# Retimed opening of the masked-linear and gated-FFN kernel: first two product sets, third and fourth token tiles, mask staging and first hidden-activation reload

A Trainium2 kernel in Tile, reviewed for correctness before it was run.

## The reference

~~~python
import numpy as np
import jax
import jax.numpy as jnp
def _softmax(x, axis=-1):
    return jax.nn.softmax(x, axis=axis)
def _gelu(x):
    return jax.nn.gelu(x, approximate=True)
def _silu(x):
    return jax.nn.silu(x)
def _sigmoid(x):
    return jax.nn.sigmoid(x)
def _layernorm(x, axis=-1, eps=1e-05):
    m = jnp.mean(x, axis=axis, keepdims=True)
    v = jnp.var(x, axis=axis, keepdims=True)
    return (x - m) / jnp.sqrt(v + eps)
def _scatter_add(tgt, idx, src, axis=0):
    return tgt.at[idx].add(src)
def _segment_sum(src, seg, n):
    return jax.ops.segment_sum(src, seg, n)
kernel_name = 'mk_recurrent_d1_jaxref_r8_570c44'
def setup_inputs(seed: int=0):
    np.random.seed(seed)
    _w = jnp.asarray
    def _L0_attn_setup():
        import jax, jax.numpy as jnp
        import numpy as np
        BLOCK_H = 32
        BLOCK_W = 32
        N_FEAT = 512
        K_FEAT = 512
        key = jax.random.key(seed)
        k1, k2, k3 = jax.random.split(key, 3)
        data = jax.random.normal(k1, (4, 128, K_FEAT), dtype=jnp.float32)
        weight = jax.random.normal(k2, (N_FEAT, K_FEAT), dtype=jnp.float32) * 0.02
        nb, kb = (N_FEAT // BLOCK_H, K_FEAT // BLOCK_W)
        block_pattern = jax.random.randint(k3, (nb, kb), 0, 2, dtype=jnp.int32)
        mask = jnp.repeat(jnp.repeat(block_pattern, BLOCK_H, axis=0), BLOCK_W, axis=1)
        return {'data': data, 'weight': weight, 'mask': mask}
    _L0_attn_in = _L0_attn_setup()
    def _L0_ffn_setup():
        import jax, jax.numpy as jnp
        import numpy as np
        RMS_EPS = 1e-05
        key = jax.random.key(seed)
        k1, k2, k3, k4 = jax.random.split(key, 4)
        B, S, H, I = (1, 256, 512, 1792)
        x = jax.random.normal(k1, (B, S, H), dtype=jnp.float32)
        ln_w = jnp.ones((H,), dtype=jnp.float32)
        gate_w = jax.random.normal(k2, (I, H), dtype=jnp.float32) * 0.02
        up_w = jax.random.normal(k3, (I, H), dtype=jnp.float32) * 0.02
        down_w = jax.random.normal(k4, (H, I), dtype=jnp.float32) * 0.02
        return {'x': x, 'ln_w': ln_w, 'gate_w': gate_w, 'up_w': up_w, 'down_w': down_w}
    _L0_ffn_in = _L0_ffn_setup()
    _d = {'L0_attn_data': _L0_attn_in['data'], 'L0_attn_weight': _L0_attn_in['weight'], 'L0_attn_mask': _L0_attn_in['mask'], 'L0_ffn_ln_w': _L0_ffn_in['ln_w'], 'L0_ffn_gate_w': _L0_ffn_in['gate_w'], 'L0_ffn_up_w': _L0_ffn_in['up_w'], 'L0_ffn_down_w': _L0_ffn_in['down_w']}
    _x0 = _d['L0_attn_data']
    _d['L0_attn_data'] = jax.random.normal(jax.random.fold_in(jax.random.key(seed), 1), (2, 1024, 512), dtype=_x0.dtype)
    del _x0
    return _d
def reference(L0_attn_data, L0_attn_weight, L0_attn_mask, L0_ffn_ln_w, L0_ffn_gate_w, L0_ffn_up_w, L0_ffn_down_w):
    def _L0_attn_ref(data, weight, mask):
        import jax, jax.numpy as jnp
        import numpy as np
        BLOCK_H = 32
        BLOCK_W = 32
        N_FEAT = 512
        K_FEAT = 512
        N, K = weight.shape
        nb, kb = (N // BLOCK_H, K // BLOCK_W)
        block_mask = mask.reshape(nb, BLOCK_H, kb, BLOCK_W).astype(jnp.float32).sum(axis=(1, 3)) > 0
        elem_mask = jnp.repeat(jnp.repeat(block_mask, BLOCK_H, axis=0), BLOCK_W, axis=1)
        w_masked = weight * elem_mask.astype(weight.dtype)
        out = jnp.einsum('bsk,nk->bsn', data, w_masked)
        return out
    def _L0_ffn_ref(x, ln_w, gate_w, up_w, down_w):
        import jax, jax.numpy as jnp
        import numpy as np
        RMS_EPS = 1e-05
        var = jnp.mean(jnp.square(x), axis=-1, keepdims=True)
        nx = x * jax.lax.rsqrt(var + RMS_EPS) * ln_w
        g = jnp.einsum('bsh,ih->bsi', nx, gate_w)
        u = jnp.einsum('bsh,ih->bsi', nx, up_w)
        return jnp.einsum('bsi,hi->bsh', jax.nn.silu(g) * u, down_w)
    x = L0_attn_data
    xn = _layernorm(x, axis=-1)
    s = _L0_attn_ref(xn, L0_attn_weight, L0_attn_mask)
    g = _silu(_L0_ffn_ref(xn, L0_ffn_ln_w, L0_ffn_gate_w, L0_ffn_up_w, L0_ffn_down_w))
    x = x + s * g
    return x
~~~

## The kernel before

This version passed the check below.

~~~python
from contextlib import ExitStack
import concourse.bass as bass
import concourse.tile as tile
from concourse import mybir
from concourse.masks import make_identity
from concourse._compat import with_exitstack
F32 = mybir.dt.float32
I32 = mybir.dt.int32
AF = mybir.ActivationFunctionType
ALU = mybir.AluOpType
AX = mybir.AxisListType
P = 128
W = 512
BLK = 32
EPS = 1e-5
OUTER = (1, 2, 6, 5, 7, 3, 4)
@with_exitstack
def tile_masked_linear_gated_ffn(
    ctx: ExitStack,
    tc: tile.TileContext,
    x: bass.AP,
    x_t: bass.AP,
    ln_w: bass.AP,
    gu: bass.AP,
    wm: bass.AP,
    mask: bass.AP,
    down: bass.AP,
    out_t: bass.AP,
):
    nc = tc.nc
    NT, H = x.shape
    KC = H // P
    G = gu.shape[0]
    NTT = NT // W
    TT = W // P
    assert KC == 4 and NTT == 4
    h_dram = tc.dram_tile([7, G, 2, P, W], F32, name="h_dram")
    s_dram = tc.dram_tile([KC, NTT, P, W], F32, name="s_dram")
    rms_dram = tc.dram_tile([NT], F32, name="rms_dram")
    acc_dram = tc.dram_tile([G + 1, P, 4, W], F32, name="acc_dram")
    dw_dram = tc.dram_tile([4, P, G, 256], F32, name="dw_dram")
    const = ctx.enter_context(tc.tile_pool(name="const", bufs=1))
    small = ctx.enter_context(tc.tile_pool(name="small", bufs=2))
    big = ctx.enter_context(tc.tile_pool(name="big", bufs=1))
    ps = ctx.enter_context(tc.tile_pool(name="ps", bufs=1, space=bass.MemoryType.PSUM))
    HD = {1: 0, 2: 1, 3: 2, 5: 3, 6: 4, 7: 5, 4: 6}
    events = []
    EARLY = {}
    def at(pos, fn, *args):
        events.append((pos, len(events), fn, args))
    RINGS = (("B1", 7), ("B2", 7), ("B6", 7), ("B5", 7), ("B7", 7), ("B3", 7), ("B4", 7),
             ("acc", 8), ("v5", 9), ("vc", 4), ("s5", 2), ("s2", 2),
             ("a1", 6), ("free", 3), ("q", 5), ("s", 4), ("c1", 4), ("tmp", 6))
    mem = big.tile([P, sum(n for _, n in RINGS), W], F32, tag="mem", name="mem")
    ring, first_slot = {}, {}
    for tag, n in RINGS:
        first_slot[tag] = sum(m for _, m in ring.values())
        ring[tag] = [0, n]
    F = first_slot
    def slot(tag, name=None):
        i, n = ring[tag]
        ring[tag][0] += 1
        return mem[:, first_slot[tag] + i % n, :]
    def slots(i, n):
        return mem[:, i : i + n, :]
    PSB = {"X": 3, "Y": 2, "Z": 1, "V": 2}
    def bank(tag, name):
        return ps.tile([P, W], F32, tag=tag, name=name, bufs=PSB[tag])
    def add(eng, o, a, b, op=ALU.add):
        eng.tensor_tensor(o, a, b, op)
    dve, pool, act = nc.vector, nc.gpsimd, nc.scalar
    lnw_sb = const.tile([P, KC], F32, tag="lnw", name="lnw_sb")
    ident = const.tile([P, P], F32, tag="ident", name="ident")
    blockones = const.tile([P, P], F32, tag="blockones", name="blockones")
    keep = const.tile([P, 4, 16], F32, tag="keep", name="keep")
    def constants():
        make_identity(nc, ident)
        nc.gpsimd.memset(blockones, 0.0)
        for b in range(P // BLK):
            nc.gpsimd.memset(blockones[b * BLK : (b + 1) * BLK, b * BLK : (b + 1) * BLK], 1.0)
    xt, raw, stat = {}, {}, {}
    agg = small.tile([P, NTT, TT, 2], F32, tag="agg", name="agg", bufs=1)
    rms = small.tile([P, NTT, TT], F32, tag="rms", name="rms", bufs=1)
    def load_x(t):
        for i in range(TT):
            xt[t, i] = mem[:, first_slot[("B6", "vc", "v5", "B4")[t]] + i, :]
            eng = nc.scalar if t == 0 and i >= 2 else nc.sync
            eng.dma_start(xt[t, i], x[(t * TT + i) * P : (t * TT + i + 1) * P, :])
    def stats(t, i):
        st = small.tile([P, 6], F32, tag="st", name=f"st_{t}_{i}")
        nc.vector.bn_stats(st, xt[t, i])
        nc.vector.bn_aggr(agg[:, t, i, :], st)
    def factors(t):
        scl = small.tile([P, TT], F32, tag="scl", name=f"scl_{t}")
        nb = small.tile([P, TT], F32, tag="nb", name=f"nb_{t}")
        stat[t] = (scl, nb)
        def last():
            nc.vector.reciprocal(scl, scl)
            nc.vector.scalar_tensor_tensor(nb, agg[:, t, :, 0], -1.0, scl, ALU.mult, ALU.mult)
        return [lambda: nc.vector.tensor_scalar(scl, agg[:, t, :, 1], 1.0 + EPS, EPS * EPS, ALU.mult, ALU.add),
                lambda: nc.scalar.activation(scl, scl, AF.Sqrt), last]
    def normalise(t, i, eng):
        scl, nb = stat[t]
        if eng is dve:
            nc.vector.tensor_scalar(xt[t, i], xt[t, i], scl[:, i : i + 1], nb[:, i : i + 1], ALU.mult, ALU.add)
            return
        nc.scalar.activation(xt[t, i], xt[t, i], AF.Identity, bias=nb[:, i : i + 1], scale=scl[:, i : i + 1])
    pt = {}
    def transpose(t, c, i, tag):
        if (t, c) not in pt:
            pt[t, c] = bank(tag, f"pt_{t}_{c}")
        nc.tensor.transpose(pt[t, c][:, i * P : (i + 1) * P], xt[t, i][:, c * P : (c + 1) * P], ident)
    def evacuate(t, c, eng):
        K, k, Hh, n = c // 2, c % 2, t // 2, t % 2
        tag = {(0, 0): "B1", (1, 0): "B2", (1, 1): "B3"}[K, Hh]
        r = slot("tmp" if (k, n) == (0, 1) else tag, f"raw_{c}_{t}")
        if eng is act:
            nc.scalar.copy(r, pt[t, c])
        else:
            nc.vector.tensor_copy(r, pt[t, c])
        raw[c, t] = r
    def rms_factor():
        def first():
            nc.vector.tensor_scalar_add(rms, agg[:, :, :, 1], EPS)
            nc.vector.reciprocal(rms, rms)
            nc.vector.tensor_mul(rms, agg[:, :, :, 1], rms)
            nc.vector.tensor_scalar_add(rms, rms, EPS)
        return [first, lambda: nc.scalar.activation(rms, rms, AF.Sqrt)]
    def rms_store():
        b = bank("V", "rms_rows")
        nc.tensor.transpose(b[: NTT * TT, :P], rms.rearrange("p t i -> p (t i)"), ident)
        rows = small.tile([NTT * TT, P], F32, tag="rms_rows", name="rms_rows", bufs=1)
        nc.vector.tensor_copy(rows, b[: NTT * TT, :P])
        nc.sync.dma_start(rms_dram.rearrange("(i p) -> i p", p=P), rows)
    rms_bc = {}
    def rms_rows(t):
        rms_bc[t] = mem[:, F["a1"] + t, :]
        nc.sync.dma_start(rms_bc[t], rms_dram[t * W : (t + 1) * W].unsqueeze(0).to_broadcast([P, W]))
    bblk, bop = {}, {}
    def outer_b(q, k, n, eng):
        B = lambda K, H_: pt[2 + n, k] if (K, H_) == (0, 1) else raw[2 * K + k, 2 * H_ + n]
        if q in (1, 2, 3):
            bblk[q, k, n] = B(*{1: (0, 0), 2: (1, 0), 3: (1, 1)}[q])
            return
        o = mem[:, F["free"], :] if (q, k, n) == (4, 0, 1) else slot("tmp" if (k, n) == (0, 1) else f"B{q}")
        a, b = {
            5: lambda: (B(0, 1), B(0, 0)),
            6: lambda: (B(1, 1), bblk[5, k, n]),
            7: lambda: (B(1, 1), B(0, 1)),
            4: lambda: (B(1, 0), bblk[6, k, n]),
        }[q]()
        add(eng, o, a, b, ALU.subtract)
        bblk[q, k, n] = o
    def inner_b(q, m, eng):
        b11, b12, b21, b22 = (bblk.get((q, k, n)) for k in (0, 1) for n in (0, 1))
        if q in (1, 2):
            b11, b21, b22 = (raw.get((2 * (q - 1) + k, n)) for k, n in ((0, 0), (1, 0), (1, 1)))
        o = slot(f"B{q}", f"t{q}_{m}")
        if q in (1, 2):
            b12 = pt[1, 2 * (q - 1)]
            if m == 6:
                b22 = pt[1, 2 * (q - 1) + 1]
        a, b = {
            5: lambda: (b12, b11),
            6: lambda: (b22, bop[q, 5]),
            7: lambda: (b22, b12),
            4: lambda: (b21, bop[q, 6]),
        }[m]()
        add(eng, o, a, b, ALU.subtract)
        bop[q, m] = o
    def operand(q, m):
        if m in (1, 2, 3):
            k, n = {1: (0, 0), 2: (1, 0), 3: (1, 1)}[m]
            if q in (1, 2, 3):
                K, Hh = {1: (0, 0), 2: (1, 0), 3: (1, 1)}[q]
                return raw[2 * K + k, 2 * Hh + n]
            return bblk[q, k, n]
        return bop[q, m]
    BLOCKS = (6, 5, 7, 3, 4)
    aq, aop, wblk = {}, {}, {}
    def w_slots(g):
        return (F["s"], F["s"] + 5) if g % 2 else (F["q"], F["a1"] + 4)
    def load_a(g, K):
        aq[g, 0, K] = mem[:, F["a1"] + 2 * (g % 3) + K, :]
        nc.sync.dma_start(aq[g, 0, K], gu[g, 0, K] if g < G else wm[0, K])
    def scaled(o, a, g, K, eng=act):
        if g == G:
            if o is not a:
                nc.scalar.copy(o, a)
            return
        for c in range(2):
            cols, w = slice(c * 256, (c + 1) * 256), lnw_sb[:, 2 * K + c : 2 * K + c + 1]
            if eng is pool:
                nc.gpsimd.tensor_scalar(o[:, cols], a[:, cols], w, None, ALU.mult)
            else:
                nc.scalar.mul(o[:, cols], a[:, cols], w)
    def scale_a(g, K, eng=act):
        scaled(aq[g, 0, K], aq[g, 0, K], g, K, eng)
    def load_block(g):
        i, _ = w_slots(g)
        wblk[g] = [mem[:, i + k, :] for k in range(5)]
        for k, (R, K) in ((1, (1, 0)), (4, (1, 1)), (0, (0, 0)), (3, (0, 1))):
            nc.sync.dma_start(wblk[g][k], gu[g, R, K] if g < G else wm[R, K])
    def outer_a(g):
        b = wblk[g]
        v = {}
        def in_bank(k, K):
            v[k] = bank("V", f"a{k}_{g}")
            scaled(v[k], b[k], g, K)
        return [lambda: scaled(b[2], b[1], g, 0), lambda: scaled(b[4], b[4], g, 1), lambda: in_bank(1, 0),
                lambda: in_bank(0, 0), lambda: add(dve, b[1], v[1], b[4]),
                lambda: add(dve, b[2], v[0], b[2], ALU.subtract), lambda: add(dve, b[0], b[1], v[0], ALU.subtract),
                lambda: in_bank(3, 1), lambda: add(dve, b[3], v[3], b[0], ALU.subtract)]
    mrows = {}
    def load_mask(R, K):
        mrows[R, K] = mem[:, F["v5"] + 2 * R + K, :].bitcast(I32)
        nc.sync.dma_start(mrows[R, K], mask[R, K])
    mask_sums = small.tile([P, 4, 16], F32, tag="mask_sums", name="mask_sums", bufs=1)
    def mask_rows(R, K):
        nc.vector.tensor_reduce(mask_sums[:, 2 * R + K, :], mrows[R, K].rearrange("p (b j) -> p b j", j=BLK), AX.X, ALU.add)
    def mask_blocks():
        pm = bank("V", "pm")
        nc.tensor.matmul(pm[:, :64], blockones, mask_sums.rearrange("p a b -> p (a b)"), start=True, stop=True)
        nc.vector.tensor_scalar(keep.rearrange("p a b -> p (a b)"), pm[:, :64], 0.0, None, ALU.is_gt)
    def mask_a(v, R, K):
        v = v.rearrange("p (b j) -> p b j", j=BLK)
        k = keep[:, 2 * R + K, :].unsqueeze(2).to_broadcast([P, 16, BLK])
        nc.gpsimd.tensor_tensor(v, v, k, ALU.mult)
    def inner_a(g, part, k0=0, n=2):
        if part == 1:
            i, si, qs = F["a1"] + 2 * (g % 3), F["s"] + 2 * (g % 2), (1, 2)
        else:
            i, si, qs = *w_slots(g), BLOCKS
        a, s = slots(i + k0, n), slots(si + k0, n)
        a11, a21, a12, a22 = (a[:, :, k * P : (k + 1) * P] for k in range(4))
        s1, s2, s3, s4 = (s[:, :, k * P : (k + 1) * P] for k in range(4))
        for k in range(n):
            aop[g, qs[k0 + k]] = {1: a11[:, k], 2: a12[:, k], 3: s4[:, k], 4: a22[:, k],
                                  5: s1[:, k], 6: s2[:, k], 7: s3[:, k]}
        return [lambda: add(pool, s1, a21, a22), lambda: add(pool, s2, s1, a11, ALU.subtract),
                lambda: add(pool, s4, a12, s2, ALU.subtract), lambda: add(pool, s3, a11, a21, ALU.subtract)]
    def weights(g, q, m):
        if q < 3 and m in (1, 2, 4):
            return aq[g, 0, q - 1][:, {1: 0, 2: 2, 4: 3}[m] * P :][:, :P]
        return aop[g, q][m]
    def instance(j, g, q, prior, dest, after):
        st = {}
        seeded = j > 0
        def mm(m, tag, key, first):
            if first and key not in st:
                st[key] = bank(tag, f"{key}_{j}")
            nc.tensor.matmul(st[key], weights(g, q, m), operand(q, m), start=first and not (key == "z" and seeded),
                             stop=True, skip_group_check=True)
        def seed():
            if seeded:
                st["z"] = bank("Z", f"z_{j}")
                nc.scalar.copy(st["z"], st["x"])
            else:
                st["s1"] = slot("s2", f"s1_{j}")
                nc.scalar.copy(st["s1"], st["x"])
        def snap(key, name, i):
            s = st[name] = slot(name, f"{name}_{j}")
            if prior is None:
                nc.scalar.copy(s, st[key])
            else:
                add(dve, s, st[key], prior(i))
        def total(key, name, i):
            if key == "z" and not seeded:
                name = "s1"
            if name:
                add(dve, dest(i), st[key], st[name])
            elif prior is None:
                nc.scalar.copy(dest(i), st[key])
            else:
                add(dve, dest(i), st[key], prior(i))
        at(EARLY.get((j, 0), 7 * j + 1), seed)
        for off, m, tag, first, snapshot, out in (
            (0, 1, "X", True, None, None),
            (2, 5, "Y", True, ("s5", 3), None),
            (3, 2, "Z", True, None, (None, 0)),
            (4, 6, "X", False, ("s2", 1), None),
            (6, 3, "Y", False, None, ("s2", 1)),
            (8, 7, "X", False, None, ("s5", 3)),
            (12, 4, "X", False, None, (None, 2)),
        ):
            key, pos = tag.lower(), 7 * j + off
            at(EARLY.get((j, m), pos), mm, m, tag, key, first)
            if snapshot:
                at(pos + 1, snap, key, *snapshot)
            elif out:
                pos += 2.3 if prior is None and m == 2 and seeded else 1
                at(pos, total, key, *out)
                after(out[1], pos)
    def group(g, where):
        def tiles(i):
            return lambda k: mem[:, i + k, :]
        acc, v5, c1 = tiles(F["acc"] + 4 * (g % 2)), tiles(F["v5"] + 4 * (g % 2)), tiles(F["c1"] if g % 2 else F["vc"])
        vc = tiles(F["tmp"] + 2 if g % 2 else F["vc"])
        h11 = tiles(F["a1"])
        gate = {}
        def silu(key, t):
            gate[key] = bank("V", f"gate_{g}_{key[2]}")
            nc.scalar.activation(gate[key], t(), AF.Silu)
        hs, hpos = {}, {}
        def h_out(key, a, b, n):
            nc.vector.tensor_mul(a(), gate[key], b())
            hs[key] = a()
            q = {(0, 0): 1, (1, 0): 2, (1, 1): 3}.get(key[:2])
            if q:
                nc.sync.dma_start(h_dram[HD[q], g, n], a())
        def done(R, Hh, tiles):
            ready = {}
            def after(i, pos):
                r, n = divmod(i, 2)
                if g == G:
                    at(pos + 1, lambda: nc.sync.dma_start(s_dram[2 * R + r, 2 * Hh + n], tiles(i)))
                    return
                ready[i] = pos
                if n in ready and n + 2 in ready:
                    key = (R, Hh, n)
                    p = max(ready[n] + 1.2, ready[n + 2] - 0.5, SILU)
                    at(p, silu, key, lambda: tiles(n))
                    hpos[key] = max(p, ready[n + 2]) + 1.3
                    at(hpos[key], h_out, key, lambda: tiles(n), lambda: tiles(n + 2), n)
            return after
        def summed(dst, src, into, then=None, engines=(pool,) * 4):
            def after(i, pos):
                at(pos + 1.2, lambda: add(engines[i], into(i), dst(i), src(i)))
                if then:
                    then(i, pos + 3.2)
            return after
        nothing = lambda i, pos: None
        setup = {
            1: (None, acc, nothing),
            2: (acc, c1, done(0, 0, c1)),
            6: (acc, acc, nothing),
            5: (None, v5, summed(v5, acc, vc)),
            7: (acc, acc, summed(v5, acc, v5, done(1, 1, v5), (dve, dve, pool, pool) if g < G else (pool,) * 4)),
            3: (vc, vc, done(0, 1, vc)),
            4: (acc, acc, done(1, 0, acc)),
        }
        for q in setup:
            instance(where[g, q], g, q, *setup[q])
        def h_sum(q, n, tile_of, a, b):
            o = hs[q, n] = tile_of()
            add(pool, o, hs[a + (n,)], hs[b + (n,)], ALU.subtract)
            nc.sync.dma_start(h_dram[HD[q], g, n], o)
        sums, rest = slots(F["acc"] + 4 * (g % 2), 4), 7 * where[g, BLOCKS[0]]
        at(7 * where[g, 1] + 15, lambda: nc.sync.dma_start(acc_dram[g], sums))
        at(rest - (14 if g else 6), lambda: nc.sync.dma_start(sums, acc_dram[g]))
        if g < G:
            def again():
                nc.sync.dma_start(slots(F["a1"], 2), h_dram[HD[1], g].rearrange("n p w -> p n w"))
                hs.update({(0, 0, n): h11(n) for n in range(2)})
            at(rest + 24, again)
            pos = 0
            for n in (1, 0):
                for q, t, i, a, b in ((5, vc, n + 2, (0, 1), (0, 0)), (7, v5, n + 2, (1, 1), (0, 1)),
                                      (6, vc, n, (1, 1), (5,))):
                    pos = max(pos, hpos[0, 1, n], hpos[1, 1, n]) + 1.45
                    at(pos, h_sum, q, n, lambda t=t, i=i: t(i), a, b)
            for n in (1, 0):
                pos = max(pos, hpos[1, 0, n]) + 1.45
                at(pos, h_sum, 4, n, lambda n=n: acc(n + 2), (1, 0), (6,))
    K3 = G // 2
    assert G == 2 * K3 + 1
    dq, ds, dh, dt = {}, {}, {}, {}
    def quad_d(i):
        return slots(i, 4).rearrange("p s w -> p (s w)")[:, : G * 256].rearrange("p (f w) -> p f w", w=256)
    def load_d(q, i):
        dq[q] = quad_d(i)
        src = {1: (0, 0), 2: (0, 1), 4: (1, 1)}.get(q)
        nc.sync.dma_start(dq[q], down[src] if src else dw_dram[(6, 3, 7, 5).index(q)])
    def outer_d(f):
        a = slots(F["a1"] + 2, 2).rearrange("p s w -> p (s w)").rearrange("p (b w) -> p b w", w=256)
        o = mem[:, F["v5"] + 8, :].rearrange("p (b w) -> p b w", w=256)
        (a11, a12, a21, a22), (s3, s1) = (a[:, b] for b in range(4)), (o[:, b] for b in range(2))
        def load():
            for b in range(4):
                nc.sync.dma_start(a[:, b], down[b // 2, b % 2, :, f])
        def store():
            nc.sync.dma_start(dw_dram[0:2, :, f].rearrange("b p w -> p b w"), a[:, 0:2])
            nc.sync.dma_start(dw_dram[2:4, :, f].rearrange("b p w -> p b w"), o)
        v = {}
        def in_bank():
            v[0] = bank("V", f"down_{f}").rearrange("p (b w) -> p b w", w=256)
            nc.scalar.copy(v[0], a[:, 0::2])
        return [load, in_bank, lambda: add(dve, s3, v[0][:, 0], a21, ALU.subtract), lambda: add(dve, s1, v[0][:, 1], a22),
                lambda: add(dve, a11, s1, v[0][:, 0], ALU.subtract), lambda: add(pool, a12, a12, a11, ALU.subtract), store]
    def inner_d(q, i):
        s = slots(i, 3).rearrange("p s w -> p (s w)").rearrange("p (m k w) -> p m k w", m=4, k=K3)
        a11, a21, a12, a22 = (dq[q][:, k : k + K3, r : r + P] for k in (0, K3) for r in (0, P))
        ds[q] = {5: s[:, 0], 6: s[:, 1], 3: s[:, 2], 7: s[:, 3], 1: a11, 2: a12, 4: a22}
        return [lambda: add(pool, s[:, 0], a21, a22), lambda: add(pool, s[:, 1], s[:, 0], a11, ALU.subtract),
                lambda: add(pool, s[:, 2], a12, s[:, 1], ALU.subtract), lambda: add(pool, s[:, 3], a11, a21, ALU.subtract)]
    def load_h(q, i, part):
        n, f0, f1 = part
        if n == 0 and f0 == 0:
            dh[q] = slots(i, 2 * G).rearrange("p (n f) w -> p n f w", n=2)
        nc.sync.dma_start(dh[q][:, n, f0:f1, :], h_dram[HD[q], f0:f1, n].rearrange("f p w -> p f w"))
    def inner_h(q, m, i):
        b11, b12, b21, b22 = (dh[q][:, n, k : k + K3, :] for k in (0, K3) for n in (0, 1))
        t = dt[q, m] = slots(i, K3)
        a, b = {5: lambda: (b12, b11), 6: lambda: (b22, dt[q, 5]),
                7: lambda: (b22, b12), 4: lambda: (b21, dt[q, 6])}[m]()
        add(dve, t, a, b, ALU.subtract)
    def first_h(q, k, i5, i7):
        st = {}
        def in_bank():
            st[0] = bank("V", f"h_{k}")
            nc.scalar.copy(st[0], dh[q][:, 1, k, :])
        def sums():
            for m, i in ((5, i5), (7, i7)):
                dt.setdefault((q, m), slots(i, K3))
            add(dve, dt[q, 5][:, k, :], st[0], dh[q][:, 0, k, :], ALU.subtract)
            add(dve, dt[q, 7][:, k, :], dh[q][:, 1, K3 + k, :], st[0], ALU.subtract)
        return in_bank, sums
    fin, at_later = {}, []
    def load_final(R, Hh, i, slot_s, slot_x):
        r, n = divmod(i, 2)
        t, m = 2 * Hh + n, 2 * R + r
        fin[m, t] = mem[:, slot_s, :], mem[:, slot_x, :]
        nc.sync.dma_start(fin[m, t][0], s_dram[m, t])
        s_tile = fin[m, t][0]
        at_later.append(lambda: nc.gpsimd.tensor_tensor(s_tile, s_tile, rms_bc[t], ALU.mult))
        nc.sync.dma_start(fin[m, t][1], x_t[m * P : (m + 1) * P, t * W : (t + 1) * W])
    def finish(R, Hh, i, y, pos, eng, part=slice(0, W), source=None):
        r, n = divmod(i, 2)
        t, m = 2 * Hh + n, 2 * R + r
        b = {}
        def silu():
            b[0] = bank("V", f"silu_{m}_{t}")
            nc.scalar.activation(b[0][:, part], y[:, part] if source is None else source(), AF.Silu)
        def last():
            add(eng, y[:, part], y[:, part], fin[m, t][1][:, part])
            nc.sync.dma_start(out_t[m * P : (m + 1) * P, t * W : (t + 1) * W][:, part], y[:, part])
        at(pos, silu)
        at(pos + 1.2, lambda: nc.vector.tensor_mul(y[:, part], b[0][:, part], fin[m, t][0][:, part]))
        at(pos + 2.2, last)
    def down_instance(o, q, where_, prior, dest, after):
        st = {}
        def mm(k, key, w, b, first):
            if first and key not in st:
                st[key] = bank(key[0].upper(), f"d{key}_{q}")
            nc.tensor.matmul(st[key], w(), b(), start=first and key != "z", stop=True, skip_group_check=True)
        last_set, parts = q == DOWN[-1], (slice(0, W // 2), slice(W // 2, 3 * W // 4), slice(3 * W // 4, W))
        def last_four(products):
            four = [(lambda k=k: ds[q][4][:, k, :], lambda k=k: dt[q, 4][:, k, :]) for k in range(K3)]
            four.append((lambda: dq[q][:, G - 1, P :], lambda: dh[q][:, 0, G - 1, :]))
            for part in parts:
                for w, b in four:
                    def one(w=w, b=b, part=part):
                        nc.tensor.matmul(st[part.start][:, part], w(), b()[:, part], start=False, stop=True,
                                         skip_group_check=True)
                    products.append((one, (part.stop - part.start) / W))
        def base_of_last():
            for part, tag in zip(parts, "XXY"):
                st[part.start] = bank(tag, f"part_{part.start}")
                add(dve, st[part.start][:, part], st["x"][:, part], prior(2)[:, part])
        products = []
        for m, key in ((1, "x"), (5, "y"), (6, "x"), (2, "z"), (None, "z"), (None, "v"), (7, "x"), (3, "y"), (None, "y"),
                       (4, "x"), (None, "x")):
            if m is None:
                r, n = {"z": (0, 0), "v": (1, 1), "y": (0, 1), "x": (1, 0)}[key]
                products.append((key, lambda r=r: dq[q][:, G - 1, r * P : (r + 1) * P],
                                 lambda n=n: dh[q][:, n, G - 1, :], key == "v"))
                continue
            if last_set and m == 4:
                last_four(products)
                break
            for k in range(K3):
                b = {1: lambda k=k: dh[q][:, 0, k, :], 2: lambda k=k: dh[q][:, 0, K3 + k, :],
                     3: lambda k=k: dh[q][:, 1, K3 + k, :]}.get(m, lambda k=k, m=m: dt[q, m][:, k, :])
                products.append((key, lambda k=k, m=m: ds[q][m][:, k, :], b, k == 0 and m in (1, 5)))
        assert len(products) == (33 if last_set else 25)
        pos = where_(21)
        for k, p in enumerate(products):
            if callable(p[0]):
                at(pos, p[0])
                pos += p[1]
            else:
                at(where_(k), mm, k, *p)
        def seed():
            st["z"] = bank("Z", f"dz_{q}")
            nc.scalar.copy(st["z"], st["x"])
        def snap(key, name, i):
            s = st[name] = slot(name)
            if prior is None:
                nc.scalar.copy(s, st[key])
            else:
                add(dve, s, st[key], prior(i))
        def total(key, i, name):
            if name:
                add(dve, dest(i), st[key], st[name])
            elif prior is None:
                nc.scalar.copy(dest(i), st[key])
            else:
                add(dve, dest(i), st[key], prior(i))
        at(where_(3), seed)
        at(where_(6), snap, "y", "s5", 3)
        at(where_(9), snap, "x", "s2", 1)
        at(where_(14), lambda: add(dve, st["s5"], st["v"], st["s5"]))
        for k, key, i, name in ((13, "z", 0, None), (17, "x", 3, "s5"), (21, "y", 1, "s2"), (25, "x", 2, None)):
            if last_set and k == 25:
                break
            at(where_(k), total, key, i, name)
            after(i, where_(k))
        if last_set:
            at(where_(17) + 0.1, base_of_last)
            for part, pos in zip(parts, (where_(23), where_(24), where_(25))):
                finish(1, 0, 2, yacc(2), pos, dve, part, lambda part=part: st[part.start][:, part])
    QUADS = ((0, 0), (1, 0), (0, 1), (1, 1))
    order = [(g, q) for g in range(G + 1) for q in (1, 2)]
    order += [(g, q) for g in range(G + 1) for q in BLOCKS]
    where = {gq: j for j, gq in enumerate(order)}
    N = len(order)
    END = 7 * N
    T = lambda us: (us - 14.9) / 0.86
    EARLY.update({(0, 1): T(11.5), (0, 0): T(12.6), (1, 1): T(12.7), (0, 2): T(12.8)})
    SILU = 26.2
    at(T(-10), load_x, 0)
    at(T(-10), lambda: nc.sync.dma_start(lnw_sb, ln_w))
    for K in range(2):
        at(T(-10), load_a, 0, K)
    at(T(-10), load_x, 1)
    for K in range(2):
        at(T(-10), load_a, 1, K)
    at(T(-10), load_x, 2)
    for K in range(2):
        at(T(-10), load_a, 2, K)
    at(T(-10), load_x, 3)
    at(T(-10), constants)
    def plan(pos, step, todo):
        for i, fn in enumerate(todo):
            at(pos + step * i, fn)
    def warm(n, b):
        for _ in range(n):
            nc.tensor.matmul(b[:, :P], ident, ident, start=True, stop=True, skip_group_check=True)
    at(T(1.4), lambda: warm(30, bank("V", "idle")))
    for t, p, step in ((0, T(8.2), 0), (1, T(13.4), 0), (2, 14.5, 1.3), (3, 22.0, 1.3)):
        plan(p, step, factors(t))
    for i in range(TT):
        half = act if i < 2 else dve
        at(T(4.5 + 0.85 * i), stats, 0, i)
        at(T(9.0 + 0.7 * (i % 2)), normalise, 0, i, half)
        at(T(10.1 + 0.8 * i), stats, 1, i)
        at(T(14.2 + 0.7 * (i % 2)), normalise, 1, i, half)
        for c in range(KC):
            at(T((10.2, 10.6, 11.0, 11.8)[c] + 0.1 * i), transpose, 0, c, (2, 3, 0, 1)[i], "XYYX"[c])
            at(T(15.3 + 0.4 * c + 0.1 * i), transpose, 1, c, (2, 3, 0, 1)[i], "XVVY"[c])
    at(T(6.0), scale_a, 0, 0, pool)
    at(T(8.2), scale_a, 0, 1, pool)
    for c in range(KC):
        at(T((10.7, 11.3, 11.9, 14.0)[c]), evacuate, 0, c, act)
        at((5.6, T(16.0), 6.0, 3.14)[c], evacuate, 1, c, act)
    for us, q, m in ((15.9, 1, 5), (16.6, 1, 6), (17.2, 1, 7), (17.8, 2, 5), (18.4, 1, 4), (19.0, 2, 6),
                     (19.6, 2, 7), (20.3, 2, 4)):
        at(T(us), inner_b, q, m, dve)
    for q in (1, 2):
        for k in (0, 1):
            for n in (0, 1):
                at(8, outer_b, q, k, n, None)
    at(T(16.4), scale_a, 1, 0)
    at(5.2, scale_a, 1, 1)
    for i in range(TT):
        at(9.6 + 1.2 * i, stats, 2, i)
        at(17.2 + 1.3 * i, stats, 3, i)
        at((30.2, 37.0, 40.9, 44.0)[i], normalise, 2, i, act)
        at(26.5 + 2.4 * i, normalise, 3, i, dve)
    plan(22.2, 1.3, rms_factor())
    for t, p0 in ((3, 37.5), (2, 51.5)):
        n = t % 2
        for k, c in enumerate((2, 3, 0, 1)):
            for i in range(TT):
                at(p0 + 2 * k + 0.01 * i, transpose, t, c, i, "V")
            if c >= 2:
                at(p0 + 2 * k + 1.2, evacuate, t, c, act)
            else:
                at(p0 + 2 * k + 1.2, outer_b, 5, c, n, dve)
                at(p0 + 2 * k + 1.21, outer_b, 7, c, n, dve)
    for k in (0, 1):
        for n in (0, 1):
            at(58, outer_b, 3, k, n, None)
    for n, p0 in ((1, 46), (0, 60)):
        for k in (0, 1):
            at(p0 + 1.5 * k, outer_b, 6, k, n, dve)
            at(p0 + 2.2 + 1.7 * k + (16 if n == 1 else 4), outer_b, 4, k, n, pool)
    for q, p in ((6, 63), (5, 70), (7, 78), (4, 90), (3, 113)):
        for off, m, eng in ((0, 5, dve), (3, 6, dve), (5.5, 7, pool), (7.5, 4, pool)):
            at(p + off, inner_b, q, m, eng)
    todo = {}
    for g in range(G + 1):
        p, rest = 7 * where[g, 1], 7 * where[g, BLOCKS[0]]
        for K in range(2):
            if g > 2:
                at(p - 22, load_a, g, K)
            if g == G:
                at(p - (10.4, 7.3)[K], lambda K=K: mask_a(aq[G, 0, K], 0, K))
            elif g > 1:
                at(p - (10.4, 7.3)[K], scale_a, g, K)
        if g:
            plan(p - 7, 1, inner_a(g, 1))
        else:
            plan(T(7.4), 0, inner_a(0, 1, 0, 1))
            plan(T(10.0), 0, inner_a(0, 1, 1, 1))
        at(rest - 29, load_block, g)
        def block_sums(g=g):
            for k, fn in enumerate(outer_a(g)):
                todo[g, k] = fn
        at(rest - 20, block_sums)
        if g == G:
            for k, (R, K) in ((1, (1, 0)), (4, (1, 1)), (0, (0, 0)), (3, (0, 1))):
                at(rest - 20.5, lambda k=k, R=R, K=K: mask_a(wblk[G][k], R, K))
        for k, off in enumerate((-19.9, -19.3, -18.1, -17, -15.95, -15.94, -15.93, -15.3, -13.95)):
            at(rest + off, lambda g=g, k=k: todo[g, k]())
        plan(rest - 13, 2.5, inner_a(g, 2, 0, 5))
    for f in range(G):
        for off, fn in zip((8, 24.6, 26.05, 26.06, 26.07, 27.5, 30), outer_d(f)):
            at(7 * where[f, BLOCKS[0]] + off, fn)
    for i, (R, K) in enumerate(QUADS):
        at(62, load_mask, R, K)
        at(68 + 1.5 * i, mask_rows, R, K)
    at(79.5, mask_blocks)
    at(120, rms_store)
    for t in range(NTT):
        at(END + 13, rms_rows, t)
    for g in range(G + 1):
        group(g, where)
    taken = {p for p, _, fn, _ in events if fn.__name__ == "mm"}
    free = [p for p in range(END, END + 25 * 7 + 20) if p not in taken]
    DOWN = (1, 2, 6, 5, 7, 3, 4)
    def D(o):
        return lambda k: free[25 * o + k] if 25 * o + k < 25 * len(DOWN) else free[25 * o + k - 1] + 1
    H0, H1 = F["B1"], F["B6"]
    TS = [F["B7"] + K3 * k for k in range(5)]
    first_t = {5: F["q"] - 1, 7: F["vc"], 6: F["a1"], 4: TS[1]}
    b11, b12, b21, b22, e0, e1 = (0, 0, K3), (1, 0, K3), (0, K3, 2 * K3), (1, K3, 2 * K3), (0, G - 1, G), (1, G - 1, G)
    QD, later = (F["a1"] + 4, F["acc"], F["s"] + 5), {}
    for o, q in enumerate(DOWN):
        if o == 0:
            parts = [(p, 7 * where[4, 6] + 4 * k) for k, p in enumerate((b11, b12, b22, b21, e0, e1))]
        elif o == 1:
            parts = [(p, END - 22 + 7 * p[0]) for p in (b11, b21, e0, b12, b22, e1)]
        else:
            d = D(o - 2)
            parts = [(b11, d(4)), (b12, d(4) + 0.1), (b21, d(14)), (b22, d(21)), (e0, d(25) + 1), (e1, d(25) + 1.1)]
        for part, pos in parts:
            at(pos, load_h, q, (H0, H1)[o % 2], part)
        for k, m in enumerate((5, 6, 7, 4)):
            if o:
                at(D(o - 1)((3, 8, 12, 18)[k]) + 0.3, inner_h, q, m, TS[(4 * o + k + 3) % 5])
            elif m in (6, 4):
                at(END + {6: -1.95, 4: 7.5}[m], inner_h, q, m, first_t[m])
        if o == 0:
            for k in range(K3):
                in_bank, sums = first_h(q, k, first_t[5], first_t[7])
                at(END - 24.4 + 7 * k, in_bank)
                at(END - 22.95 + 7 * k, sums)
        at((END - 29.8, END - 14, END + 7)[o] if o < 3 else D(o - 2)(4), load_d, q, QD[o % 3])
        def weight_sums(q=q, i=F["q"] + 2 - 3 * (o % 2), o=o):
            for k, fn in enumerate(inner_d(q, i)):
                later[o, k] = fn
        for k in range(4):
            pos = END + (-6, -4.8, 2, 4)[k] if o == 0 else D(o - 1)(10) + 2.5 * k
            if k == 0:
                at(pos, weight_sums)
            at(pos, lambda o=o, k=k: later[o, k]())
    YACC, YV5, YC = F["v5"], F["v5"] + 4, F["vc"]
    yacc, yv5, yc = (lambda i, f=f: mem[:, f + i, :] for f in (YACC, YV5, YC))
    fin_slots = tuple(range(F["acc"] + 4, F["acc"] + 8)), tuple(range(F["tmp"] + 2, F["tmp"] + 6))
    for (R, Hh), pos in (((0, 0), [D(0)(16)] * 4), ((1, 1), [D(2)(8)] * 4),
                         ((0, 1), [D(4)(20), D(4)(24), D(5)(3), D(5)(7)]),
                         ((1, 0), [D(5)(18), D(5)(22), D(6)(1), D(6)(5)])):
        for i, p in zip((0, 3, 1, 2), pos):
            at(p, load_final, R, Hh, i, fin_slots[0][i], fin_slots[1][i])
            at(p + 9, lambda: at_later.pop(0)())
    def finishing(R, Hh, y, lag, eng):
        return lambda i, pos: finish(R, Hh, i, y(i), pos + lag, eng)
    def y_sum(into, lag, then=None):
        def after(i, pos):
            at(pos + 1.2, lambda: add(pool, into(i), yv5(i), yacc(i)))
            if then:
                then(i, pos + lag)
        return after
    setup = {
        1: (None, yacc, lambda i, pos: None),
        2: (yacc, yc, finishing(0, 0, yc, 1.2, pool)),
        6: (yacc, yacc, lambda i, pos: None),
        5: (None, yv5, y_sum(yc, 0)),
        7: (yacc, yacc, y_sum(yv5, 3.2, finishing(1, 1, yv5, 0, pool))),
        3: (yc, yc, finishing(0, 1, yc, 1.2, pool)),
        4: (yacc, yacc, finishing(1, 0, yacc, 1.2, dve)),
    }
    for o, q in enumerate(DOWN):
        down_instance(o, q, D(o), *setup[q])
    with tc.manual_schedule():
        for _, _, fn, args in sorted(events, key=lambda e: e[:2]):
            fn(*args)
def kernel(**inputs):
    import numpy as np
    import concourse.bacc as bacc
    from concourse.bass_utils import run_bass_kernel_spmd
    def a(name):
        return np.asarray(inputs[name])
    x = a("L0_attn_data")
    B, S, H = x.shape
    KC = H // P
    G = a("L0_ffn_gate_w").shape[0] // P // 2
    def quads(m):
        return m.reshape(2, 2, P, 2, 2, P).transpose(0, 3, 5, 4, 1, 2).reshape(2, 2, P, 4 * P)
    def gate_up(m):
        return m.reshape(2, G, P, 2, 2, P).transpose(1, 0, 3, 5, 4, 2)[:, :, :, :, :, None, :]
    gu = np.concatenate([gate_up(a("L0_ffn_gate_w")), gate_up(a("L0_ffn_up_w"))], axis=5)
    down = a("L0_ffn_down_w").reshape(2, 2, P, 2, G, P)
    laid = {
        "x": x.reshape(B * S, H),
        "x_t": x.reshape(B * S, H).T,
        "ln_w": a("L0_ffn_ln_w").reshape(KC, P).T,
        "gu": gu.reshape(G, 2, 2, P, 4 * P),
        "wm": quads(a("L0_attn_weight")),
        "mask": quads(a("L0_attn_mask")),
        "down": down.transpose(0, 3, 5, 4, 1, 2).reshape(2, 2, P, G, 2 * P),
    }
    nc = bacc.Bacc("TRN2", target_bir_lowering=False, num_devices=1)
    arrays, args = {}, []
    for name, m in laid.items():
        m = np.ascontiguousarray(m)
        arrays[f"in_{name}"] = m
        args.append(
            nc.dram_tensor(f"in_{name}", m.shape, mybir.dt.from_np(m.dtype), kind="ExternalInput").ap()
        )
    args.append(nc.dram_tensor("out_0", (H, B * S), F32, kind="ExternalOutput").ap())
    with tile.TileContext(nc) as tc:
        tile_masked_linear_gated_ffn(tc, *args)
    r = run_bass_kernel_spmd(nc, [arrays], core_ids=[0])
    return r.results[0]["out_0"].T.reshape(B, S, H)
~~~

## The change

The change fills the TensorE gaps at the start of the kernel. The second product set issues its second product as soon as its operand is evacuated, in a Y bank of its own, and its first partial sum goes through an SBUF slot that already carries the prior total. Statistics, normalisation and transposes of token tiles 2 and 3 move later, and two operand differences go to GpSimd. The mask rows are staged in the `q` slots, because tile 2 now stays longer in `v5`. The hidden activations for the first down-projection set are loaded in pieces spread over the block phase.

~~~diff
--- before.py
+++ after.py
@@ -212,9 +212,9 @@
                 lambda: add(dve, b[2], v[0], b[2], ALU.subtract), lambda: add(dve, b[0], b[1], v[0], ALU.subtract),
                 lambda: in_bank(3, 1), lambda: add(dve, b[3], v[3], b[0], ALU.subtract)]
     mrows = {}
     def load_mask(R, K):
-        mrows[R, K] = mem[:, F["v5"] + 2 * R + K, :].bitcast(I32)
+        mrows[R, K] = mem[:, F["q"] + 2 * R + K, :].bitcast(I32)
         nc.sync.dma_start(mrows[R, K], mask[R, K])
     mask_sums = small.tile([P, 4, 16], F32, tag="mask_sums", name="mask_sums", bufs=1)
     def mask_rows(R, K):
         nc.vector.tensor_reduce(mask_sums[:, 2 * R + K, :], mrows[R, K].rearrange("p (b j) -> p b j", j=BLK), AX.X, ALU.add)
@@ -244,21 +244,24 @@
             return aq[g, 0, q - 1][:, {1: 0, 2: 2, 4: 3}[m] * P :][:, :P]
         return aop[g, q][m]
     def instance(j, g, q, prior, dest, after):
         st = {}
-        seeded = j > 0
+        seeded = j > 1
         def mm(m, tag, key, first):
             if first and key not in st:
-                st[key] = bank(tag, f"{key}_{j}")
+                st[key] = bank("Y" if key == "z" and j == 1 else tag, f"{key}_{j}")
             nc.tensor.matmul(st[key], weights(g, q, m), operand(q, m), start=first and not (key == "z" and seeded),
                              stop=True, skip_group_check=True)
         def seed():
             if seeded:
                 st["z"] = bank("Z", f"z_{j}")
                 nc.scalar.copy(st["z"], st["x"])
             else:
                 st["s1"] = slot("s2", f"s1_{j}")
-                nc.scalar.copy(st["s1"], st["x"])
+                if prior is None:
+                    nc.scalar.copy(st["s1"], st["x"])
+                else:
+                    add(dve, st["s1"], st["x"], prior(0))
         def snap(key, name, i):
             s = st[name] = slot(name, f"{name}_{j}")
             if prior is None:
                 nc.scalar.copy(s, st[key])
@@ -288,8 +291,10 @@
             if snapshot:
                 at(pos + 1, snap, key, *snapshot)
             elif out:
                 pos += 2.3 if prior is None and m == 2 and seeded else 1
+                if m == 2:
+                    pos = EARLY.get((j, "z"), pos)
                 at(pos, total, key, *out)
                 after(out[1], pos)
     def group(g, where):
         def tiles(i):
@@ -515,9 +520,10 @@
     where = {gq: j for j, gq in enumerate(order)}
     N = len(order)
     END = 7 * N
     T = lambda us: (us - 14.9) / 0.86
-    EARLY.update({(0, 1): T(11.5), (0, 0): T(12.6), (1, 1): T(12.7), (0, 2): T(12.8)})
+    EARLY.update({(0, 1): T(11.5), (0, 0): T(12.6), (1, 1): T(12.7), (0, 2): T(12.8), (1, 2): T(12.9),
+                  (1, 0): 4.5, (1, "z"): 7.0})
     SILU = 26.2
     at(T(-10), load_x, 0)
     at(T(-10), lambda: nc.sync.dma_start(lnw_sb, ln_w))
     for K in range(2):
@@ -536,9 +542,9 @@
     def warm(n, b):
         for _ in range(n):
             nc.tensor.matmul(b[:, :P], ident, ident, start=True, stop=True, skip_group_check=True)
     at(T(1.4), lambda: warm(30, bank("V", "idle")))
-    for t, p, step in ((0, T(8.2), 0), (1, T(13.4), 0), (2, 14.5, 1.3), (3, 22.0, 1.3)):
+    for t, p, step in ((0, T(8.2), 0), (1, T(13.4), 0), (2, 36.0, 1.2), (3, 36.1, 1.2)):
         plan(p, step, factors(t))
     for i in range(TT):
         half = act if i < 2 else dve
         at(T(4.5 + 0.85 * i), stats, 0, i)
@@ -546,30 +552,30 @@
         at(T(10.1 + 0.8 * i), stats, 1, i)
         at(T(14.2 + 0.7 * (i % 2)), normalise, 1, i, half)
         for c in range(KC):
             at(T((10.2, 10.6, 11.0, 11.8)[c] + 0.1 * i), transpose, 0, c, (2, 3, 0, 1)[i], "XYYX"[c])
-            at(T(15.3 + 0.4 * c + 0.1 * i), transpose, 1, c, (2, 3, 0, 1)[i], "XVVY"[c])
+            at(T((15.3, 15.7, 16.1, 16.9)[c] + 0.1 * i), transpose, 1, c, (2, 3, 0, 1)[i], "XVVV"[c])
     at(T(6.0), scale_a, 0, 0, pool)
     at(T(8.2), scale_a, 0, 1, pool)
     for c in range(KC):
-        at(T((10.7, 11.3, 11.9, 14.0)[c]), evacuate, 0, c, act)
+        at(T((10.7, 11.3, 11.9, 12.85)[c]), evacuate, 0, c, act)
         at((5.6, T(16.0), 6.0, 3.14)[c], evacuate, 1, c, act)
-    for us, q, m in ((15.9, 1, 5), (16.6, 1, 6), (17.2, 1, 7), (17.8, 2, 5), (18.4, 1, 4), (19.0, 2, 6),
-                     (19.6, 2, 7), (20.3, 2, 4)):
-        at(T(us), inner_b, q, m, dve)
+    for us, q, m, eng in ((15.9, 1, 5, dve), (16.6, 1, 6, dve), (17.2, 1, 7, dve), (17.8, 2, 5, dve), (18.4, 1, 4, pool),
+                          (18.5, 2, 6, dve), (19.6, 2, 7, dve), (19.8, 2, 4, pool)):
+        at(T(us), inner_b, q, m, eng)
     for q in (1, 2):
         for k in (0, 1):
             for n in (0, 1):
                 at(8, outer_b, q, k, n, None)
     at(T(16.4), scale_a, 1, 0)
     at(5.2, scale_a, 1, 1)
     for i in range(TT):
-        at(9.6 + 1.2 * i, stats, 2, i)
-        at(17.2 + 1.3 * i, stats, 3, i)
-        at((30.2, 37.0, 40.9, 44.0)[i], normalise, 2, i, act)
-        at(26.5 + 2.4 * i, normalise, 3, i, dve)
-    plan(22.2, 1.3, rms_factor())
-    for t, p0 in ((3, 37.5), (2, 51.5)):
+        at(14.0 + 2.5 * i, stats, 2, i)
+        at(25.0 + 3 * i, stats, 3, i)
+        at((44.0, 51.0, 55.2, 58.2)[i], normalise, 2, i, act)
+        at(40.5 + 2.4 * i, normalise, 3, i, dve)
+    plan(36.2, 1.2, rms_factor())
+    for t, p0 in ((3, 51.5), (2, 65.5)):
         n = t % 2
         for k, c in enumerate((2, 3, 0, 1)):
             for i in range(TT):
                 at(p0 + 2 * k + 0.01 * i, transpose, t, c, i, "V")
@@ -579,14 +585,14 @@
                 at(p0 + 2 * k + 1.2, outer_b, 5, c, n, dve)
                 at(p0 + 2 * k + 1.21, outer_b, 7, c, n, dve)
     for k in (0, 1):
         for n in (0, 1):
-            at(58, outer_b, 3, k, n, None)
-    for n, p0 in ((1, 46), (0, 60)):
+            at(72, outer_b, 3, k, n, None)
+    for n, p0 in ((1, 60), (0, 74)):
         for k in (0, 1):
             at(p0 + 1.5 * k, outer_b, 6, k, n, dve)
             at(p0 + 2.2 + 1.7 * k + (16 if n == 1 else 4), outer_b, 4, k, n, pool)
-    for q, p in ((6, 63), (5, 70), (7, 78), (4, 90), (3, 113)):
+    for q, p in ((6, 77), (5, 83), (4, 89), (7, 100), (3, 118)):
         for off, m, eng in ((0, 5, dve), (3, 6, dve), (5.5, 7, pool), (7.5, 4, pool)):
             at(p + off, inner_b, q, m, eng)
     todo = {}
     for g in range(G + 1):
@@ -617,10 +623,10 @@
     for f in range(G):
         for off, fn in zip((8, 24.6, 26.05, 26.06, 26.07, 27.5, 30), outer_d(f)):
             at(7 * where[f, BLOCKS[0]] + off, fn)
     for i, (R, K) in enumerate(QUADS):
-        at(62, load_mask, R, K)
-        at(68 + 1.5 * i, mask_rows, R, K)
+        at(50, load_mask, R, K)
+        at(62 + 3.5 * i, mask_rows, R, K)
     at(79.5, mask_blocks)
     at(120, rms_store)
     for t in range(NTT):
         at(END + 13, rms_rows, t)
@@ -637,9 +643,9 @@
     b11, b12, b21, b22, e0, e1 = (0, 0, K3), (1, 0, K3), (0, K3, 2 * K3), (1, K3, 2 * K3), (0, G - 1, G), (1, G - 1, G)
     QD, later = (F["a1"] + 4, F["acc"], F["s"] + 5), {}
     for o, q in enumerate(DOWN):
         if o == 0:
-            parts = [(p, 7 * where[4, 6] + 4 * k) for k, p in enumerate((b11, b12, b22, b21, e0, e1))]
+            parts = [(p, 7 * where[min(k, 4) + 1, 6] + 11) for k, p in enumerate((b11, b12, b22, b21, e0, e1))]
         elif o == 1:
             parts = [(p, END - 22 + 7 * p[0]) for p in (b11, b21, e0, b12, b22, e1)]
         else:
             d = D(o - 2)
~~~

## The check

The check is the build for the chip, then a run in the instruction-level simulator with its race detector on. The run must end, and the outputs must be finite and agree with the reference within bounds. The ways it can end:

A. it passes
B. a data race: two accesses to the same memory (SBUF, PSUM or DRAM) that nothing orders, a PSUM bank conflict among them
C. a semaphore race: a wait that different increments can meet, or an increment or clear that is not ordered with a wait and can change what the wait sees
D. deadlock or hang: instructions wait on each other for ever, whether the build finds the cycle, the simulator stops, or the run times out
E. NaN or inf turns up in an output or on the way
F. wrong values: finite, but they differ from the reference by more than the check allows
G. a read of memory that was never written or still holds another tile's data, or an access out of bounds
H. the build refuses the kernel: no space, an operand or instruction that the hardware rules do not allow, or a check of the builder such as low-precision accumulation
I. the chip stops the program with an error

## The review, before the run

G = 7, N = 56, END = 392 and `T(us) = (us - 14.9) / 0.86`. Every `mem` slot is a slice of one tile, so Tile orders overlapping accesses by emission order. The risks are therefore a slot overwritten before its last reader is emitted, a value read before it is made, and more live PSUM tiles than banks.

**Instance j = 1, values.** `seeded = j > 1` makes its z product start with `start=True`.
- The operand `raw[3, 0]` is evacuated at T(12.85), and the product follows at T(12.9).
- The seed at 4.5 reads `prior(0)`, which is `acc(0)`, written by j = 0's total at 4. `x_1` then holds only product 1, since product 6 comes at 11.
- The total at 7.0 adds `z_1` and `s1`, giving P1 + P2 + prior as before.
- Its destination, `vc` slot 66, held `xt[1, 0]`. The last transpose of tile 1 is at T(17.2) = 2.67.

**`s2` ring (2 slots).** The order is `s1_0` (slot 0, last read at 4), `s1_1` (slot 1, written 4.5, read 7.0), `s2_0` (slot 0, written 5, read 7), `s2_1` (slot 1, written 12). No overlap.

**Y banks (2).** `pt[0,1]` and `pt[0,2]` are evacuated by T(11.9). `z_1` starts at T(12.9) and `y_0` at 2. Both have their last read at 7, and `y_1` starts at 9. Moving `pt[1,3]` to V makes this fit.

**V banks (2), the tightest place.**
- `pt[1,3]` is first written at T(16.9) = 2.33 while `pt[1,2]` is live. `pt[1,1]` is last read by `inner_b(1, 6)` at T(16.6) = 1.98, so its bank is free in order.
- `evacuate(1, 1)` at T(16.0) ties with the last transpose at T(15.7 + 0.3). The sum rounds to 16.0 and the transpose was appended first, so the order holds.
- Tile 3's transposes use 51.5 to 58.71 and tile 2's use 65.5 to 72.71. The gates of j = 7 and j = 9 start at 57.5 and 71.5, so at most two are live.

**X and Z.** `x_1` takes the bank of `pt[0,0]`, and `pt[1,0]` that of `pt[0,3]`; `x_0` ends at 13, before `x_2` at 14. `z_2` at 15 relies on written bits in Z, which `z_0`'s full-width start product set.

**Mask rows.** They sit in slots 83..86, loaded at 50 and last read at 72.5. `load_block(0)` writes 83, 84, 86 and 87 at 83, and `outer_a(0)` first writes 85 at 92.1. `xt[2]` stays in 57..60 until 71.5, and `v5` is next written after 119.

**Tiles 2 and 3.** Stats end at 34, factors run 36.0 to 38.5 and `rms_factor` starts at 36.2. Normalise ends at 47.7 (tile 3) and 58.2 (tile 2), before transposes at 51.5 and 65.5. `scl` and `nb` have two buffers, free since tile 1 was normalised.

**Block operands.**
- `bblk[5]` is made at 56.7 to 72.7, `bblk[6]` at 60 to 75.5, and `bblk[4]` at 78.2 to 81.9, after `bblk[6]`.
- `bblk[4,0,1]` lives in `free` slot 80, which `inner_a(0, 2)` overwrites from 99. Its readers are at 89 and 94.5; moving q = 4 ahead of q = 7 keeps this true.
- `raw[2,3]` in `tmp` slot 98 is last read at 123.5; group 1 writes there after 154.
- `xt[3]` in 42..45 is done by 57.6, and B4 is first written at 79.9.
- q = 3's sums (118 to 125.5) precede j = 19 at 133; q = 7's (100 to 107.5) precede 126.

**GpSimd moves.** `inner_b(1, 4)` and `inner_b(2, 4)` read only `raw` and `bop`, both SBUF. The Trainium skill's PSUM page bars GpSimd from PSUM; nothing here breaks that.

**`load_h` for q = 1.** Loads run at 158 to 298 into slots 0..13. The q = 1, 2 operands are last used at 117, and `h_dram[HD[1]]` is complete by 105.3. The first piece creates `dh[1]`, and the first use is after 367.

**Numerics and space.** Only one fp32 addition order changes; no allocation grows.

Least trust: the V bank handover from `pt[1,1]` to `pt[1,3]`, separated only by 1.98 against 2.33.

A 0.91, B 0.01, C 0.005, D 0.025, E 0.005, F 0.025, G 0.01, H 0.005, I 0.005

Forecast: A

## The result

The version passed the check. It also gave the right result on a Trainium2 chip.

## An earlier try

An earlier version of this change gave wrong values:

~~~text
output 0 (2, 1024, 512): relative error 3.124e-02 (under 2e-2 is asked for); farthest at (0, 947, 495): -1.5475255250930786 for 0.9846994876861572
~~~

From that version to this one:

~~~diff
--- before.py
+++ after.py
@@ -591,7 +591,7 @@
         for k in (0, 1):
             at(p0 + 1.5 * k, outer_b, 6, k, n, dve)
             at(p0 + 2.2 + 1.7 * k + (16 if n == 1 else 4), outer_b, 4, k, n, pool)
-    for q, p in ((6, 77), (5, 84), (7, 92), (4, 104), (3, 118)):
+    for q, p in ((6, 77), (5, 83), (4, 89), (7, 100), (3, 118)):
         for off, m, eng in ((0, 5, dve), (3, 6, dve), (5.5, 7, pool), (7.5, 4, pool)):
             at(p + off, inner_b, q, m, eng)
     todo = {}
@@ -644,7 +644,7 @@
     QD, later = (F["a1"] + 4, F["acc"], F["s"] + 5), {}
     for o, q in enumerate(DOWN):
         if o == 0:
-            parts = [(p, 7 * where[4, 6] + 4 * k) for k, p in enumerate((b11, b12, b22, b21, e0, e1))]
+            parts = [(p, 7 * where[min(k, 4) + 1, 6] + 11) for k, p in enumerate((b11, b12, b22, b21, e0, e1))]
         elif o == 1:
             parts = [(p, END - 22 + 7 * p[0]) for p in (b11, b21, e0, b12, b22, e1)]
         else:
~~~

## Which parts matter

Each of these was run through the same check:

- the change without its part at lines 216 to 251 (from `mrows[R, K] = mem[:, F["v5"] + 2 * R + K, :].bitcast(I32)`) of the kernel before: deadlocked ("DeadlockException: Deadlock detected! / Tile z_1_230 (needed by I-231, InstMatmult from kernel.py::252) is waiting for a slot of tag 'Z' of pool 'ps' (bufs=1); all of that tag's slots are held by z_0_227. / If the tiles on a line above must be live at the same time, raise bufs= for their tag or give some of them another tag.")
- the change without its part at lines 260 to 292 (from `nc.scalar.copy(st["s1"], st["x"])`) of the kernel before: passed the check
- the change without its part at lines 519 to 540 (from `EARLY.update({(0, 1): T(11.5), (0, 0): T(12.6), (1, 1): T(12.7), (0, 2`) of the kernel before: read memory that it had not written, or went out of bounds ("RuntimeError: Attempt to read data for sbuf tensor agg_79 (id: 11) accessed memory that's partially uninitialized")

## Why

**By the code, the `free` slot for q = 4 decided the earlier try.** `outer_b(4, 0, 1)` puts its result in `mem[:, F["free"], :]`, which is slot 80. `inner_a(0, 2)` writes its sums to `F["a1"] + 4`, slots 78 to 82, in four steps at 99, 101.5, 104 and 106.5. `inner_b(4, m)` reads slot 80 as `b12` for m = 5 and m = 7.

- With the shipped `(4, 89)` those reads fall at 89 and 94.5, before 99.
- With the earlier `(4, 104)` they fell at 104 and 109.5, after at least two column blocks and then all four had become weight sums.

All `mem` slots are views of one tile, so Tile ordered these accesses as traced. By that reading the result was wrong numbers with no race. The reported farthest point, (0, 947, 495), fits: q = 4 feeds only `done(1, 0, acc)`, which is token half 0 and, in the masked linear, features 256 to 511.

The fix also moved the first `load_h` pieces. By reading, both timings are safe: slots 0 to 13 are last used as operands at 117, and `h_dram[HD[1]]` is complete before 158. No run separates the two edits.

**The bank of `z_1`.** In code order:

- `z_0` is first written at T(12.8) = -2.44.
- `z_1` is first written at T(12.9) = -2.33.
- `z_0` is last read by `total` at 4.

Tag Z has one buffer. Without the part at 216 to 251, `z_1` asks for Z while `z_0` still has a read to come, and the build reports that deadlock. `bank("Y" if key == "z" and j == 1 else tag, ...)` avoids it. Y has two buffers: `z_1` and `y_0` hold them until 7, and `y_1` starts at 9. Moving `pt[1,3]` to V keeps a third tile out of Y.

The cut part also held `seeded = j > 1` and the mask slots. Left in `v5`, the masks would land at 50 on `xt[2]`, which is transposed until 71.5. The deadlock came first, so that effect was not run.

**Statistics before factors.** Stats now run from 14.0 to 21.5 for tile 2 and from 25.0 to 34.0 for tile 3. Factors start at 36.0 and 36.1, and `rms_factor` at 36.2. Without the part at 519 to 540, `factors(2)` starts at 14.5, when only the entry for i = 0 of tile 2 is written. That matches the reported partially uninitialized read of `agg`.

**The prior in the first sum of j = 1.** Since `total` for an unseeded z adds only `s1`, `seed` must carry the prior: `add(dve, st["s1"], st["x"], prior(0))`. At 4.5 `acc(0)` has been written (at 4), and `x_1` holds product 1 only, since product 6 comes at 11.

The run without lines 260 to 292 copies `st["x"]` alone. By the code it loses the prior in one gate block, 128 of 1792 hidden rows for 512 tokens, and it still passed. Its bank and slot counts also fit: the total falls at 11, before `s2_1` is written at 12.

The likely reason it passed is size. That block reaches the output only through `x + s * g`, with weights scaled by 0.02, so its effect should stay well below 2e-2.

**What is not settled.** The check cannot confirm the prior term. It rests on reading the code, and other errors of similar size in the FFN path could pass as well. The V handover between `pt[1,1]` and `pt[1,3]` and the GpSimd moves have no run of their own.

## On a chip

This version did give the right result on a Trainium2 chip. The seeded Z products from j = 2 on add onto ScalarE-written data only where written bits are set; the Trainium skill's page "PSUM — Partial Sum Buffer" says ScalarE writes do not change those bits, and in this code `z_0`'s start product sets them. Nothing shown says how tight the chip comparison was, so an FFN error as small as the lost prior may be open there too.

## The review in hindsight

The forecast was right. The step that matters most is "`bblk[4,0,1]` lives in `free` slot 80, which `inner_a(0, 2)` overwrites from 99. Its readers are at 89 and 94.5". By the code, that is the place where the earlier try went wrong.

The review also named the order of stats before factors, which one of the part runs bears out. Its Y count had no part run that tests it; the deadlock in tag Z shows only that `z_1` could not stay there.

Its ranking was less good. It gave least trust to the V handover, which Tile orders and which at worst costs a wait or a build-time deadlock. The `free` slot, where a late read gives wrong values and no race, got one bullet.

"giving P1 + P2 + prior as before" was worked out properly, but the review did not ask whether the check could see that term at all. The run without that part passed, and the formula `x + s * g` with the 0.02 weights suggests why.

## What to carry to other kernels

When events on a hand-placed timetable are moved, list for each shared slot the last read and the next write in trace order. Views of one Tile tile are ordered as traced, so a read placed after the overwrite can give finite wrong values and no race. When a product is moved earlier, count the live tiles of its PSUM tag up to each tile's last read. A pass need not cover every term: here a run that by the code drops a partial sum still met the bound, so a term that reaches the output scaled down needs checking by reading or by comparing an intermediate.
